# Attention pipeline rework: per-unit PSUM slots, packed probability tiles, the causal mask moved to the Pool engine after the exponential, and early loads reordered

A Trainium2 kernel in raw Bass, reviewed for correctness before it was run.

## The reference

~~~python
import numpy as np
import jax
import jax.numpy as jnp
def _softmax(x, axis=-1):
    return jax.nn.softmax(x, axis=axis)
def _gelu(x):
    return jax.nn.gelu(x, approximate=True)
def _silu(x):
    return jax.nn.silu(x)
def _sigmoid(x):
    return jax.nn.sigmoid(x)
def _layernorm(x, axis=-1, eps=1e-05):
    m = jnp.mean(x, axis=axis, keepdims=True)
    v = jnp.var(x, axis=axis, keepdims=True)
    return (x - m) / jnp.sqrt(v + eps)
def _scatter_add(tgt, idx, src, axis=0):
    return tgt.at[idx].add(src)
def _segment_sum(src, seg, n):
    return jax.ops.segment_sum(src, seg, n)
kernel_name = 'mk_seq_postln_d1_jaxref_r4_2e2900'
def setup_inputs(seed: int=0):
    np.random.seed(seed)
    _w = jnp.asarray
    def _L0_attn_setup():
        import jax, jax.numpy as jnp
        import numpy as np
        D_MODEL = 256
        N_HEADS = 16
        D_K = D_MODEL // N_HEADS
        D_V = D_MODEL // N_HEADS
        key = jax.random.key(seed)
        ks = jax.random.split(key, 9)
        B, S = (4, 512)
        s = 1.0 / np.sqrt(D_MODEL)
        return {'x': jax.random.normal(ks[0], (B, S, D_MODEL), dtype=jnp.float32), 'w_q': jax.random.uniform(ks[1], (D_MODEL, N_HEADS * D_K), jnp.float32, -s, s), 'b_q': jax.random.uniform(ks[2], (N_HEADS * D_K,), jnp.float32, -s, s), 'w_k': jax.random.uniform(ks[3], (D_MODEL, N_HEADS * D_K), jnp.float32, -s, s), 'b_k': jax.random.uniform(ks[4], (N_HEADS * D_K,), jnp.float32, -s, s), 'w_v': jax.random.uniform(ks[5], (D_MODEL, N_HEADS * D_V), jnp.float32, -s, s), 'b_v': jax.random.uniform(ks[6], (N_HEADS * D_V,), jnp.float32, -s, s), 'w_o': jax.random.uniform(ks[7], (N_HEADS * D_V, D_MODEL), jnp.float32, -s, s), 'b_o': jax.random.uniform(ks[8], (D_MODEL,), jnp.float32, -s, s)}
    _L0_attn_in = _L0_attn_setup()
    def _L0_ffn_setup():
        import jax, jax.numpy as jnp
        import numpy as np
        B, T, C, I, E = (4, 512, 256, 704, 7)
        def _swiglu(h, w1, w2, w3):
            return jax.nn.silu(h @ w1.T) * (h @ w3.T) @ w2.T
        key = jax.random.key(seed)
        ks = jax.random.split(key, 9)
        sc_c = 1.0 / np.sqrt(C)
        sc_i = 1.0 / np.sqrt(I)
        return {'x': jax.random.normal(ks[0], (B, T, C), jnp.float32), 'router_w': jax.random.normal(ks[1], (E, C), jnp.float32) * sc_c, 'routing_bias': jnp.zeros((E,), jnp.float32), 'sw1': jax.random.normal(ks[2], (I, C), jnp.float32) * sc_c, 'sw2': jax.random.normal(ks[3], (C, I), jnp.float32) * sc_i, 'sw3': jax.random.normal(ks[4], (I, C), jnp.float32) * sc_c, 'ew1': jax.random.normal(ks[5], (E, I, C), jnp.float32) * sc_c, 'ew2': jax.random.normal(ks[6], (E, C, I), jnp.float32) * sc_i, 'ew3': jax.random.normal(ks[7], (E, I, C), jnp.float32) * sc_c}
    _L0_ffn_in = _L0_ffn_setup()
    _d = {'L0_attn_x': _L0_attn_in['x'], 'L0_attn_w_q': _L0_attn_in['w_q'], 'L0_attn_b_q': _L0_attn_in['b_q'], 'L0_attn_w_k': _L0_attn_in['w_k'], 'L0_attn_b_k': _L0_attn_in['b_k'], 'L0_attn_w_v': _L0_attn_in['w_v'], 'L0_attn_b_v': _L0_attn_in['b_v'], 'L0_attn_w_o': _L0_attn_in['w_o'], 'L0_attn_b_o': _L0_attn_in['b_o'], 'L0_ffn_router_w': _L0_ffn_in['router_w'], 'L0_ffn_routing_bias': _L0_ffn_in['routing_bias'], 'L0_ffn_sw1': _L0_ffn_in['sw1'], 'L0_ffn_sw2': _L0_ffn_in['sw2'], 'L0_ffn_sw3': _L0_ffn_in['sw3'], 'L0_ffn_ew1': _L0_ffn_in['ew1'], 'L0_ffn_ew2': _L0_ffn_in['ew2'], 'L0_ffn_ew3': _L0_ffn_in['ew3']}
    _x0 = _d['L0_attn_x']
    _d['L0_attn_x'] = jax.random.normal(jax.random.fold_in(jax.random.key(seed), 1), (8, 512, 256), dtype=_x0.dtype)
    del _x0
    return _d
def reference(L0_attn_x, L0_attn_w_q, L0_attn_b_q, L0_attn_w_k, L0_attn_b_k, L0_attn_w_v, L0_attn_b_v, L0_attn_w_o, L0_attn_b_o, L0_ffn_router_w, L0_ffn_routing_bias, L0_ffn_sw1, L0_ffn_sw2, L0_ffn_sw3, L0_ffn_ew1, L0_ffn_ew2, L0_ffn_ew3):
    def _L0_attn_ref(x, w_q, b_q, w_k, b_k, w_v, b_v, w_o, b_o):
        import jax, jax.numpy as jnp
        import numpy as np
        D_MODEL = 256
        N_HEADS = 16
        D_K = D_MODEL // N_HEADS
        D_V = D_MODEL // N_HEADS
        B, S, _ = x.shape
        def split_heads(t, d):
            return t.reshape(B, S, N_HEADS, d).transpose(0, 2, 1, 3)
        q = split_heads(x @ w_q + b_q, D_K)
        k = split_heads(x @ w_k + b_k, D_K)
        v = split_heads(x @ w_v + b_v, D_V)
        scale = 1.0 / jnp.sqrt(jnp.asarray(D_K, x.dtype))
        scores = jnp.einsum('bhsd,bhtd->bhst', q, k) * scale
        causal = jnp.triu(jnp.ones((S, S), dtype=bool), k=1)
        scores = jnp.where(causal, -jnp.inf, scores)
        attn = jax.nn.softmax(scores, axis=-1)
        out = jnp.einsum('bhst,bhtd->bhsd', attn, v)
        out = out.transpose(0, 2, 1, 3).reshape(B, S, N_HEADS * D_V)
        return out @ w_o + b_o
    def _L0_ffn_ref(x, router_w, routing_bias, sw1, sw2, sw3, ew1, ew2, ew3):
        import jax, jax.numpy as jnp
        import numpy as np
        B, T, C, I, E = (4, 512, 256, 704, 7)
        def _swiglu(h, w1, w2, w3):
            return jax.nn.silu(h @ w1.T) * (h @ w3.T) @ w2.T
        b, t, c = x.shape
        shared_out = _swiglu(x, sw1, sw2, sw3)
        logits = jnp.clip(x @ router_w.T + routing_bias, -50.0, 50.0)
        probs = jax.nn.sigmoid(logits)
        num_switched = 1
        topk_probs, topk_idx = jax.lax.top_k(probs, num_switched)
        topk_probs = jnp.clip(topk_probs, 1e-08, 1.0 - 1e-08)
        xf = x.reshape(-1, c)
        sel = topk_idx.reshape(-1)
        p = topk_probs.reshape(-1)
        switched = jnp.zeros_like(xf)
        n_experts = ew1.shape[0]
        for e in range(n_experts):
            y = _swiglu(xf, ew1[e], ew2[e], ew3[e])
            w = jnp.where(sel == e, p, 0.0)
            switched = switched + w[:, None] * y
        switched = switched.reshape(b, t, c)
        total_weight = 0.5 + topk_probs.sum(axis=-1)
        total_weight = jnp.clip(total_weight[..., None] + 1e-08, 0.5, 2.0)
        return 0.5 / total_weight * shared_out + switched / total_weight
    x = L0_attn_x
    x = _layernorm(x + _L0_attn_ref(x, L0_attn_w_q, L0_attn_b_q, L0_attn_w_k, L0_attn_b_k, L0_attn_w_v, L0_attn_b_v, L0_attn_w_o, L0_attn_b_o), axis=-1)
    x = _layernorm(x + _L0_ffn_ref(x, L0_ffn_router_w, L0_ffn_routing_bias, L0_ffn_sw1, L0_ffn_sw2, L0_ffn_sw3, L0_ffn_ew1, L0_ffn_ew2, L0_ffn_ew3), axis=-1)
    return x
_drawn_inputs = setup_inputs
def setup_inputs(seed=0):
    import zlib
    import numpy as np
    out = dict(_drawn_inputs(seed))
    spreads = {'L0_ffn_routing_bias': (0.0, 0.1)}
    factors = {'L0_attn_b_q': 5.827, 'L0_attn_b_k': 8.0}
    for name, (base, spread) in spreads.items():
        noise = np.random.default_rng([zlib.crc32(name.encode()), seed]).standard_normal(out[name].shape)
        drawn = base * np.exp(spread * noise) if base else spread * noise
        out[name] = jnp.asarray(drawn.astype(out[name].dtype))
    for name, factor in factors.items():
        out[name] = (out[name] * factor).astype(out[name].dtype)
    return out
~~~

## The kernel before

This version passed the check below.

Parts that the change does not touch are left out, as marked.

~~~python
from contextlib import ExitStack
import concourse.bass as bass
from concourse import mybir
ALU = mybir.AluOpType
ACT = mybir.ActivationFunctionType
AX_X = mybir.AxisListType.X
F32 = mybir.dt.float32
BF16 = mybir.dt.bfloat16
I32 = mybir.dt.int32
U32 = mybir.dt.uint32
P = 128
B, S, D = 8, 512, 256
H, DH = 16, 16
TOK = B * S
TT = TOK // P
NT = S // P
KD = D // P
QH = 4
NQ = H // QH
QUADS = B * NQ
I, E = 704, 7
NW = E + 1
UP = 2 * I
KI = -(-I // P)
LAST = I - (KI - 1) * P
UPW, DNW = KD * UP, KI * D
SLOT = UPW + DNW
PIECE = I // 2
RT = TT + E
SORTED = RT * P
SCALE = 0.25
EPS = 1e-5
MASKED = -1e30
K_PARTS = (0, 0, 1, 1, 0, 2)
Q_PARTS = (0, 1, 0, 1, 2, 0)
NP_ = len(K_PARTS)
SR = NP_ * DH
SM = SR + 3
def wait(eng, sem, count):
    if not isinstance(count, int) or count > 0:
        eng.wait_ge(sem, count)
def block_kernel(nc, x, w_qkv, b_qk, b_v, w_o, b_o, w_r, b_r, w_sets, out):
    with ExitStack() as ctx:
        def sb(name, shape, dt=F32):
            return ctx.enter_context(nc.sbuf_tensor(name, shape, dt))
        def sem(name):
            return ctx.enter_context(nc.semaphore(name))
        qk_parts = nc.dram_tensor("qk_parts", [2, 3, QUADS * QH * DH, S], BF16, kind="Internal").ap()
        rows_in = nc.dram_tensor("rows_in", [TOK + SORTED, D], F32, kind="Internal").ap()
        rows_out = nc.dram_tensor("rows_out", [TOK + SORTED, D], F32, kind="Internal").ap()
        weights = sb("weights", [P, NW * SLOT])
        res = sb("res", [P, TT, D])
        work = sb("work", [P, 6144])
        EARLY = 4
        place = [EARLY * SLOT]
        def carve(words):
            at = place[0]
            place[0] += words
            assert place[0] <= NW * SLOT
            return weights[:, at:at + words]
        v_all = carve(B * NT * D).rearrange("p (b n c) -> p b n c", b=B, n=NT)
        shared_at = place[0]
        x_in = [carve(NT * D).rearrange("p (n c) -> p n c", n=NT) for _ in range(2)]
        xT = [carve(KD * S).rearrange("p (k n) -> p k n", k=KD) for _ in range(2)]
        qk32 = [carve(S) for _ in range(2)]
# ... lines 66 to 68 left out
        place[0] = shared_at
        q_st = [carve(QH * S // 2).bitcast(BF16).rearrange("p (h n) -> p h n", h=QH) for _ in range(NQ)]
        k_st = [carve(QH * S // 2).bitcast(BF16).rearrange("p (h n) -> p h n", h=QH) for _ in range(NQ)]
        place[0] = EARLY * SLOT
        RING = 4
        att_in = [carve(D) for _ in range(RING)]
        attT = [carve(D).rearrange("p (k n) -> p k n", k=KD) for _ in range(RING)]
        x_res = [carve(D) for _ in range(RING)]
        xb = [carve(D) for _ in range(RING)]
        hid = [carve(D) for _ in range(RING)]
        x1 = [carve(D) for _ in range(RING)]
        x1T = [carve(D).rearrange("p (k n) -> p k n", k=KD) for _ in range(RING)]
        y_own = weights[:, 0:TT * D].rearrange("p (t c) -> p t c", t=TT)
        probs = work[:, 0:4096].rearrange("p (j h n) -> p j h n", j=2, h=QH)
        o_sb = work[:, 4096:4608]
        v_ext = [work[:, 4608 + 512 * i:5120 + 512 * i].rearrange("p (n h d) -> p n h d", n=NT, h=QH) for i in range(2)]
        f_x = [work[:, 256 * i:256 * (i + 1)] for i in range(2)]
        f_xT = [work[:, 512 + 256 * i:768 + 256 * i].rearrange("p (k n) -> p k n", k=KD) for i in range(2)]
        f_s = work[:, 1024:1024 + I]
        f_h = [work[:, 1728 + I * i:1728 + I * (i + 1)] for i in range(2)]
        f_hT = [work[:, 3136 + KI * P * i:3136 + KI * P * (i + 1)].rearrange("p (k n) -> p k n", k=KI) for i in range(2)]
        f_y = [work[:, 4672 + 256 * i:4928 + 256 * i] for i in range(2)]
        ident = sb("ident", [P, P])
        ident_bf = sb("ident_bf", [P, P], BF16)
        zeros = sb("zeros", [P, D])
        ones = sb("ones", [P, P])
        mask_q = sb("mask_q", [P, P], BF16)
        mask_k = sb("mask_k", [P, P], BF16)
        before = sb("before", [P, P], BF16)
        ones_bf = sb("ones_bf", [P, P], BF16)
        bqk = sb("bqk", [P, 4])
        bv = sb("bv", [P, D])
        bo = sb("bo", [P, D])
        wo = sb("wo", [P, KD, D])
        wr = sb("wr", [P, KD, E])
        br = sb("br", [P, E])
        negmax = [sb(f"negmax{i}", [P, QH * NT]) for i in range(2)]
        m_rest = sb("m_rest", [P, QH * NT])
        m_parts = sb("m_parts", [P, P], BF16)
        m_rows = sb("m_rows", [3 * QH * NT, P], BF16)
        rden = sb("rden", [P, NT * QH])
        stats = [sb(f"stats{i}", [P, 8]) for i in range(RING)]
        std = [sb(f"std{i}", [P, 1]) for i in range(RING)]
        eps = sb("eps", [P, 1])
        rstd = [sb(f"rstd{i}", [P, 1]) for i in range(RING)]
        TE = TT * E
        grid = lambda t: t.rearrange("p (t e) -> p t e", t=TT)
# ... lines 116 to 128 left out
        ps = ctx.enter_context(nc.psum_tensor("ps", [P, 8, 512], F32))
# ... lines 130 to 143 left out
        parts_stored = [sem(f"parts_stored{i}") for i in range(2)]
        stack_loaded = [sem(f"stack_loaded{i}") for i in range(NQ)]
        ones_rows = sem("ones_rows")
        max_scored = sem("max_scored")
        max_found = sem("max_found")
        m_step = sem("m_step")
        m_split = sem("m_split")
        m_turned = sem("m_turned")
        m_copied = sem("m_copied")
        m_placed = sem("m_placed")
        scored = sem("scored")
        exped = sem("exped")
        v_ready = sem("v_ready")
        pv_done = sem("pv_done")
        o_copied = sem("o_copied")
        o_turned = sem("o_turned")
        rden_made = sem("rden_made")
        att_kept = sem("att_kept")
        w_loaded = [sem(f"w_loaded{i}") for i in range(2)]
        zero_rows = sem("zero_rows")
        x_res_in = [sem(f"x_res_in{i}") for i in range(RING)]
        att_staged = sem("att_staged")
# ... lines 166 to 200 left out
        y_stored = [sem(f"y_stored{i}") for i in range(2)]
        gathered = [sem(f"gathered{i}") for i in range(RING)]
        ysh_in = [sem(f"ysh_in{i}") for i in range(RING)]
        shared_added = sem("shared_added")
        fin_made = sem("fin_made")
        out_stored = [sem(f"out_stored{i}") for i in range(RING)]
        qk_rows = QH * DH
        qk_store = qk_parts.rearrange("w t r n -> w r t n")
        block = ctx.enter_context(nc.Block())
        U = 2 * NT
        STEPS = NQ * U
        M_TURN, S_LAG = 9, 12
        PV_LAG, O_COPY, O_TURN = S_LAG + 3, S_LAG + 10, S_LAG + 11
        def item(b, s, lag):
            d, n = divmod(s - lag, STEPS)
            if isinstance(b, int) and not 0 <= b + d < B:
                return None
            if lag == 0 and d < 0:
                return None
            return b + d, n
        CT = 8
        PROJ_LAG, NORM_LAG, STORE_LAG, X1_LAG, LOGIT_LAG = 1, 2, 3, 4, 5
        def tile_rounds(eng, body):
            def one(b):
                for s in range(CT):
                    def at(lag, b=b, s=s):
                        d, n = divmod(s - lag, CT)
                        if isinstance(b, int) and not 0 <= b + d < TT // CT:
                            return None
                        return (b + d) * CT + n, n, b + d
# ... lines 231 to 235 left out
        FT = TT + RT
        UP_LAG, DOWN_LAG = 1, 2
        STEADY = 4
# ... lines 239 to 256 left out
        def final_rounds(eng, body):
            for r in range(RING):
                body(r, r, 0)
            with eng.Fori(1, TT // RING) as i:
                for r in range(RING):
                    body(RING * i + r, r, i)
        def rounds(eng, body):
            def one(b):
                for s in range(STEPS):
# ... lines 266 to 271 left out
        def _(sp):
            for dst, src in ((bqk, b_qk), (bv, b_v), (bo, b_o), (br, b_r)):
                sp.dma_start(dst[:], src).then_inc(consts_in, 16)
            sp.dma_start(wo[:], w_o).then_inc(consts_in, 16)
            sp.dma_start(wr[:], w_r).then_inc(consts_in, 16)
            sp.dma_start(wqkv, w_qkv).then_inc(wqkv_in, 16)
            sp.wait_ge(pool_step, 5)
            sp.dma_start(rows_in[TOK:TOK + SORTED].rearrange("(t p) c -> p t c", p=P),
                         zeros[:].unsqueeze(1).broadcast_to([P, RT, D])).then_inc(zero_rows, 16)
            def proj_batch(i, par):
                b = 2 * i + par
                wait(sp, x_turned, b - 1)
                sp.dma_start(x_in[par], x[bass.ds(b * NT, NT)].rearrange("n p c -> p n c")).then_inc(x_loaded[par], 16)
            def store_batch(b):
                for m in range(4):
# ... lines 287 to 298 left out
            def load_stack(b, q):
                wait(sp, scored, U * (NQ * b + q - NQ + 1))
                for t in range(NP_):
                    for side, st, which in ((0, q_st, Q_PARTS), (1, k_st, K_PARTS)):
# ... lines 303 to 305 left out
            def place_max(b, q):
                sp.wait_ge(m_copied, NQ * b + q + 1)
                sp.dma_start(q_st[q][SR:SM].rearrange("p h n -> p (h n)"), m_rows[:]).then_inc(m_placed, 16)
            for i in range(2):
                sp.wait_ge(parts_stored[i], 16 * 2 * B)
# ... lines 311 to 325 left out
            def residual(at):
# ... lines 327 to 331 left out
                if t := at(STORE_LAG):
                    T, n, _ = t
                    sp.wait_ge(x1_made, T + 1)
                    sp.dma_start(rows_in[bass.ds(T * P, P)], x1[n % RING]).then_inc(x1_stored[n % RING], 16)
            tile_rounds(sp, residual)
            for r in range(RING):
                sp.wait_ge(x1_stored[r], 16 * TT // RING)
            def expert(s, par, shared):
                if inside(s, 0):
                    if isinstance(s, int) and s == TT:
                        sp.wait_ge(scattered, 16 * TT)
                    wait(sp, fx_turned, s - 1)
                    sp.dma_start(f_x[par], rows_in[bass.ds(s * P, P)]).then_inc(fx_loaded[par], 16)
                if inside(s, DOWN_LAG + 1):
                    t = s - DOWN_LAG - 1
                    sp.wait_ge(y_copied, t + 1)
                    sp.dma_start(rows_out[bass.ds(t * P, P)], f_y[1 - par]).then_inc(y_stored[1 - par], 16)
            ffn_steps(sp, expert, DOWN_LAG + 1)
            sp.wait_ge(h_turned, FT)
            def final(T, r, i):
                wait(sp, shared_added, T - RING + 1)
                sp.dma_start(x_res[r], rows_out[bass.ds(T * P, P)]).then_inc(ysh_in[r], 16)
            def final_store(T, r, i):
                sp.wait_ge(fin_made, T + 1)
                sp.dma_start(out[bass.ds(T * P, P)], x1[r]).then_inc(out_stored[r], 16)
            for r in range(RING):
                final(r, r, 0)
# ... lines 359 to 367 left out
        def _(pool):
            pool.memset(zeros[:], 0.0).then_inc(pool_step, 1)
            pool.memset(ones[:], 1.0).then_inc(pool_step, 1)
            pool.memset(ones_bf[:], 1.0).then_inc(pool_step, 1)
            pool.memset(m_parts[:], 0.0).then_inc(pool_step, 1)
            pool.memset(eps[:], EPS).then_inc(pool_step, 1)
            pool.wait_ge(pool_step, 5)
            z = zeros[:, 0:P]
            for dst in (ident, ident_bf):
                pool.affine_select(dst[:], z, [[-1, P]], ALU.not_equal, 1.0, 0, 1).then_inc(consts_made, 1)
            pool.affine_select(mask_q[:], z, [[-1, P]], ALU.is_ge, MASKED, 0, 1).then_inc(consts_made, 1)
            pool.affine_select(mask_k[:], z, [[1, P]], ALU.is_ge, MASKED, 0, -1).then_inc(consts_made, 1)
            pool.affine_select(before[:], ones[:], [[1, P]], ALU.is_gt, 0.0, 0, -1).then_inc(consts_made, 1)
            def middle(b):
                for m in range(4):
                    pool.wait_ge(rest_made, 4 * b + m + 1)
                    pool.tensor_tensor(parts[m % 2][:, 1], rest[m % 2], zeros[:, 0:1].broadcast_to([P, S]),
                                       ALU.add).then_inc(mid_made, 1)
            with pool.Fori(0, B) as b:
                middle(b)
            def attend(b):
                for q in range(NQ):
                    g = NQ * b + q
                    wait(pool, pv_done, NT * (g - 1) + 2 if not isinstance(g, int) or g > 1 else 0)
                    pool.wait_ge(v_kept, 2 * B)
                    pool.tensor_copy(v_ext[q % 2][:, :, :, 0:DH],
                                     v_all[:, bass.ds(b, 1), :, q * QH * DH:(q + 1) * QH * DH]
                                     .rearrange("p o n (h d) -> p (o n) h d", h=QH)).then_inc(v_ready, 1)
                    pool.wait_ge(max_found, U * (g + 1))
                    wait(pool, m_turned, g)
                    n = QH * NT
                    nm = negmax[q % 2]
                    none = zeros[:, 0:n]
                    pool.tensor_tensor(m_parts[:, 0:n], nm[:], none, ALU.add).then_inc(m_step, 1)
                    pool.wait_ge(m_step, 3 * g + 1)
                    pool.tensor_tensor(m_rest[:], nm[:], m_parts[:, 0:n], ALU.subtract).then_inc(m_step, 1)
                    pool.wait_ge(m_step, 3 * g + 2)
                    pool.tensor_tensor(m_parts[:, n:2 * n], m_rest[:], none, ALU.add).then_inc(m_step, 1)
                    pool.wait_ge(m_step, 3 * g + 3)
                    pool.tensor_tensor(m_parts[:, 2 * n:3 * n], m_rest[:], m_parts[:, n:2 * n],
                                       ALU.subtract).then_inc(m_split, 1)
            attend(0)
            with pool.Fori(1, B) as b:
                attend(b)
            pool.wait_ge(att_kept, QUADS)
            def residual(at):
                kept, new = at(STORE_LAG), at(0)
                if kept:
                    pool.wait_ge(x1_made, kept[0] + 1)
                if new:
                    T, n, b = new
                    r = n % RING
                    wait(pool, att_turned, T - RING + 1)
                    wait(pool, sum_made, T - RING + 1)
                    pool.wait_ge(x_res_in[r], 16 * (b * (CT // RING) + n // RING + 1))
                    pool.tensor_tensor(xb[r], x_res[r], bo[:], ALU.add).then_inc(xb_made, 1)
                    pool.tensor_copy(att_in[r], res[:, bass.ds(T, 1)].rearrange("p o c -> p (o c)")).then_inc(att_staged, 1)
                if kept:
                    T, n, _ = kept
                    pool.tensor_copy(res[:, bass.ds(T, 1)].rearrange("p o c -> p (o c)"), x1[n % RING]).then_inc(x1_kept, 1)
            tile_rounds(pool, residual)
            pool.iota(route[3], [[0, TT], [-1, E]], E + 1, 0, allow_small_or_imprecise_dtypes=True).then_inc(iotas_made, 1)
            pool.iota(step128, [[0, E], [P, TT]], 0, 0, allow_small_or_imprecise_dtypes=True).then_inc(iotas_made, 1)
            pool.iota(tile_no, [[1, RT], [0, E]], 0, 0, allow_small_or_imprecise_dtypes=True).then_inc(iotas_made, 1)
            pool.wait_ge(zero_rows, 16)
            pool.wait_ge(routed, 1)
            pool.wait_ge(x1_kept, TT)
            for T in range(TT):
                pool.indirect_dma_start(rows_in, bass.IndirectOffsetOnAxis(ap=pos[:, T:T + 1], axis=0),
                                        res[:, T], None).then_inc(scattered, 16)
            for i in range(2):
                pool.wait_ge(y_stored[i], 16 * ((FT + 1 - i) // 2))
            for T in range(TT):
                wait(pool, gathered[T % RING], 16 * (T // RING))
                pool.indirect_dma_start(y_own[:, T], None, rows_out,
                                        bass.IndirectOffsetOnAxis(ap=pos[:, T:T + 1], axis=0)
                                        ).then_inc(gathered[T % RING], 16)
        @block.scalar
        def _(act):
            for e in range(EARLY):
                act.dma_start(weights[:, e * SLOT:(e + 1) * SLOT], w_sets[e]).then_inc(w_loaded[0], 16)
            act.sem_inc(exped, 2)
            act.sem_inc(o_copied, 1)
            act.wait_ge(consts_in, 16 * 6)
            def project(i, par):
                b = 2 * i + par
                act.wait_ge(x_turned, b + 1)
                wait(act, v_projected, b - 1)
                for k in range(KD):
                    act.activation(xT[par][:, k], ps[:, k], ACT.Copy).then_inc(xT_copied, 1)
                for m in range(4):
                    n = 4 * b + m
                    act.wait_ge(qk_projected, n + 1)
                    wait(act, rest_made, n - 1)
                    act.activation(qk32[m % 2], ps[:, 2 + m], ACT.Identity, bias=bqk[:, m:m + 1]).then_inc(qk_read, 1)
                    if not isinstance(b, int) or n >= 2:
                        wait(act, parts_stored[m % 2], 16 * (2 * b + m // 2))
                    act.activation(parts[m % 2][:, 0], ps[:, 2 + m], ACT.Identity,
                                   bias=bqk[:, m:m + 1]).then_inc(qk_read, 1)
            project(0, 0)
            project(0, 1)
            with act.Fori(1, B // 2) as i:
                project(i, 0)
                project(i, 1)
            def step(b, s):
                if (t := item(b, s, O_COPY)) and t[1] % U == 0:
                    g = NQ * t[0] + t[1] // U
                    act.wait_ge(pv_done, NT * (g + 1) + 2)
                    act.wait_ge(o_turned, g + 1)
                    act.activation(o_sb, ps[:, 6], ACT.Copy).then_inc(o_copied, 1)
                if (t := item(b, s, S_LAG)):
                    g, u = NQ * t[0] + t[1] // U, t[1] % U
                    j, pair = u // 2, u % 2
                    act.wait_ge(scored, U * g + u + 1)
                    act.wait_ge(pv_done, NT * g + j + 1)
                    n = S - j * P
                    act.activation(probs[:, j % 2, 2 * pair:2 * pair + 2, 0:n],
                                   ps[:, 2 + 2 * (u % 2):4 + 2 * (u % 2), 0:n], ACT.Exp, scale=SCALE).then_inc(exped, 1)
                if (t := item(b, s, M_TURN)) and t[1] % U == 0:
                    g = NQ * t[0] + t[1] // U
                    act.wait_ge(m_turned, g + 1)
                    wait(act, m_placed, 16 * g)
                    n = 3 * QH * NT
                    act.activation(m_rows[:], ps[0:n, 7, 0:P // 2].bitcast(BF16), ACT.Copy).then_inc(m_copied, 1)
            rounds(act, step)
            def residual(at):
                if t := at(0):
# ... lines 495 to 546 left out
        def _(v):
            v.wait_ge(consts_in, 16 * 6)
            def project(b):
                for m in range(4):
# ... lines 551 to 557 left out
                v.wait_ge(v_projected, b + 1)
                dst = v_all[:, bass.ds(b, 1)].rearrange("p o (a n) c -> p (o a) n c", a=2)
                for a in range(2):
                    v.tensor_tensor(dst[:, a], ps[:, 6 + a].rearrange("p (n c) -> p n c", n=2),
                                    bv[:].unsqueeze(1).broadcast_to([P, 2, D]), ALU.add).then_inc(v_kept, 1)
            project(0)
            with v.Fori(1, B) as b:
                project(b)
            for i in range(2):
                v.wait_ge(parts_stored[i], 16 * 2 * B)
            v.wait_ge(v_projected, B)
            for q in range(NQ):
                v.memset(k_st[q][SR:SM], 1.0).then_inc(ones_rows, 1)
            for i in range(2):
                v.memset(v_ext[i][:, :, :, DH:2 * DH], 1.0).then_inc(ones_rows, 1)
            def step(b, s):
                if (t := item(b, s, 0)):
                    g, u = NQ * t[0] + t[1] // U, t[1] % U
                    i, pair = u // 2, u % 2
                    q = t[1] // U
                    v.wait_ge(max_scored, U * g + u + 1)
                    if u == 0:
                        wait(v, m_split, g - 1)
                    nm = negmax[q % 2][:].rearrange("p (h t) -> p h t", h=QH)
                    v.tensor_reduce(nm[:, 2 * pair:2 * pair + 2, i:i + 1], ps[:, 0:2, 0:(i + 1) * P], AX_X, ALU.max,
                                    negate=True).then_inc(max_found, 1)
                if (t := item(b, s, O_TURN + 1)) and t[1] % U == 0:
                    bb, q = t[0], t[1] // U
                    g = NQ * bb + q
                    v.wait_ge(o_turned, g + 2)
                    o = ps[:, 7].rearrange("p (t h d) -> p t h d", t=NT, h=QH)
                    v.reciprocal(rden[:].rearrange("p (t h) -> p t h", t=NT), o[:, :, :, DH]).then_inc(rden_made, 1)
                    v.wait_ge(rden_made, g + 1)
                    dst = res[:, bass.ds(NT * bb, NT), q * QH * DH:(q + 1) * QH * DH]
                    v.tensor_tensor(dst.rearrange("p t (h d) -> p t h d", h=QH), o[:, :, :, 0:DH],
                                    rden[:].rearrange("p (t h) -> p t h", t=NT).unsqueeze(3)
                                    .broadcast_to([P, NT, QH, DH]), ALU.mult).then_inc(att_kept, 1)
            rounds(v, step)
            v.wait_ge(consts_in, 16 * 6)
            def residual(at):
                new, old = at(PROJ_LAG), at(NORM_LAG)
                if old:
                    v.wait_ge(stats_made, old[0] + 1)
                if new:
                    T, n, _ = new
                    v.wait_ge(out_projected, T + 1)
                    v.wait_ge(xb_made, T + 1)
                    v.tensor_tensor(hid[n % RING], ps[:, 2 + n % 2, 0:D], xb[n % RING], ALU.add).then_inc(sum_made, 1)
                if old:
                    st = stats[old[1] % RING]
# ... lines 608 to 634 left out
            link(v.tensor_tensor(r0, ps[:, 6, 0:TE].rearrange("p (t e) -> p t e", t=TT), over_t(br[:]), ALU.add))
            v.tensor_scalar(r1, r0, 50.0, -50.0, ALU.min, ALU.max).then_inc(logits_clipped, 1)
            v.wait_ge(probs_made, 1)
            v.wait_ge(iotas_made, 3)
# ... lines 639 to 665 left out
            link(v.tensor_reduce(tile_e[:], tile_ge[:, :, 0:E - 1], AX_X, ALU.add))
            v.tensor_scalar(tile_expert[:], tile_e[:], 1.0, None, ALU.add).then_inc(routed, 1)
            def expert(s, par, shared):
                if inside(s, DOWN_LAG):
# ... lines 670 to 690 left out
            def final(T, r, i):
# ... lines 692 to 695 left out
                v.scalar_tensor_tensor(xb[r], x_res[r], share[:, bass.ds(T, 1)], tile_of(res, T), ALU.mult, ALU.add
                                       ).then_inc(shared_added, 1)
                if not first:
                    v.bn_aggr(stats[last][:, 6:8], stats[last][:, 0:6]).then_inc(var_made, 1)
                v.wait_ge(shared_added, T + 1)
                v.wait_ge(gathered[r], 16 * (i + 1))
                v.scalar_tensor_tensor(hid[r], tile_of(y_own, T), gate[:, bass.ds(T, 1)], xb[r], ALU.mult, ALU.add
                                       ).then_inc(sum_made, 1)
                v.wait_ge(sum_made, TT + T + 1)
                v.bn_stats(stats[r][:, 0:6], hid[r]).then_inc(stats_made, 1)
                if not first:
                    normalize(T - 1, last, i if r else i - 1)
            final_rounds(v, final)
            v.wait_ge(stats_made, 2 * TT)
            v.bn_aggr(stats[RING - 1][:, 6:8], stats[RING - 1][:, 0:6]).then_inc(var_made, 1)
            normalize(TT - 1, RING - 1, TT // RING - 1)
        @block.tensor
        def _(pe):
            pe.sem_inc(pv_done, 2)
            pe.sem_inc(o_turned, 1)
            pe.wait_ge(consts_made, 5)
            pe.wait_ge(consts_in, 16 * 6)
            pe.wait_ge(wqkv_in, 16)
            def project(i, par):
                b = 2 * i + par
                pe.wait_ge(x_loaded[par], 16 * (i + 1))
                wait(pe, xT_copied, KD * b)
                for k in range(KD):
                    for n in range(NT):
                        mm = pe.transpose(ps[:, k, n * P:(n + 1) * P], x_in[par][:, n, k * P:(k + 1) * P], ident[:])
                mm.then_inc(x_turned, 1)
                pe.wait_ge(xT_copied, KD * (b + 1))
                for m in range(4):
                    wait(pe, qk_read, 2 * (4 * b + m - 3))
                    for k in range(KD):
                        mm = pe.matmul(ps[:, 2 + m], wqkv[:, k, m * P:(m + 1) * P], xT[par][:, k],
                                       start=k == 0, stop=k == KD - 1)
                    mm.then_inc(qk_projected, 1)
                wait(pe, v_kept, 2 * b)
                for n in range(NT):
                    for k in range(KD):
                        mm = pe.matmul(ps[:, 6 + n // 2, (n % 2) * D:(n % 2 + 1) * D], xT[par][:, k, n * P:(n + 1) * P],
                                       wqkv[:, k, 2 * D:3 * D], start=k == 0, stop=k == KD - 1)
                mm.then_inc(v_projected, 1)
            project(0, 0)
            project(0, 1)
            with pe.Fori(1, B // 2) as i:
                project(i, 0)
                project(i, 1)
            pe.wait_ge(v_kept, 2 * B)
            pe.wait_ge(qk_read, 8 * B)
            pe.wait_ge(ones_rows, NQ + 2)
            def step(b, s):
                if (t := item(b, s, 0)):
                    g, q, u = NQ * t[0] + t[1] // U, t[1] // U, t[1] % U
                    i, pair = u // 2, u % 2
                    if u == 0:
                        pe.wait_ge(stack_loaded[q], 16 * 2 * NP_ * (t[0] + 1))
                    wait(pe, max_found, U * g + u)
                    n = (i + 1) * P
                    for a in range(2):
                        h = 2 * pair + a
                        pe.matmul(ps[:, a, 0:n], q_st[q][0:SR, h, i * P:n], k_st[q][0:SR, h, 0:n], start=True, stop=False)
                        mm = pe.matmul(ps[:, a, i * P:n], ident_bf[:], mask_q[:], start=False, stop=True)
                    mm.then_inc(max_scored, 1)
                if (t := item(b, s, S_LAG)):
                    g, q, u = NQ * t[0] + t[1] // U, t[1] // U, t[1] % U
                    j, pair = u // 2, u % 2
                    if u == 0:
                        pe.wait_ge(m_placed, 16 * (g + 1))
                    pe.wait_ge(exped, U * g + u + 1)
                    n = S - j * P
                    for a in range(2):
                        h = 2 * pair + a
                        dst = ps[:, 2 + 2 * (u % 2) + a]
                        pe.matmul(dst[:, 0:n], k_st[q][0:SM, h, j * P:(j + 1) * P], q_st[q][0:SM, h, j * P:S],
                                  start=True, stop=False)
                        mm = pe.matmul(dst[:, 0:P], ident_bf[:], mask_k[:], start=False, stop=True)
                    mm.then_inc(scored, 1)
                if (t := item(b, s, PV_LAG)) and t[1] % 2 == 0:
                    g, q, j = NQ * t[0] + t[1] // U, t[1] // U, t[1] % U // 2
                    pe.wait_ge(exped, U * g + 2 * j + 4)
                    if j == 0:
                        pe.wait_ge(v_ready, g + 1)
                        pe.wait_ge(o_copied, g + 1)
                    for h in range(QH):
                        mm = pe.matmul(ps[32 * h:32 * h + 32, 6, j * P:S], v_ext[q % 2][:, j, h],
                                       probs[:, j % 2, h, 0:S - j * P], start=j == 0, stop=j == NT - 1)
                    mm.then_inc(pv_done, 1)
                if (t := item(b, s, M_TURN)) and t[1] % U == 0:
                    g = NQ * t[0] + t[1] // U
                    pe.wait_ge(m_split, g + 1)
                    wait(pe, att_kept, g - 1)
                    pe.transpose(ps[:, 7, 0:P // 2].bitcast(BF16), m_parts[:], ident_bf[:]).then_inc(m_turned, 1)
                if (t := item(b, s, O_TURN)) and t[1] % U == 0:
                    g = NQ * t[0] + t[1] // U
                    pe.wait_ge(o_copied, g + 2)
                    wait(pe, att_kept, g)
                    pe.wait_ge(m_copied, min(g + 2, QUADS) if isinstance(g, int) else g + 2)
                    for n in range(NT):
                        mm = pe.transpose(ps[:, 7, n * P:(n + 1) * P], o_sb[:, n * P:(n + 1) * P], ident[:])
                    mm.then_inc(o_turned, 1)
            rounds(pe, step)
            pe.wait_ge(att_kept, QUADS)
            def residual(at):
                if t := at(0):
# ... lines 802 to 804 left out
                    for k in range(KD):
                        mm = pe.transpose(ps[:, n % 2, k * P:(k + 1) * P], att_in[n % RING][:, k * P:(k + 1) * P], ident[:])
                    mm.then_inc(att_turned, 1)
                if t := at(PROJ_LAG):
                    T, n, _ = t
                    pe.wait_ge(attT_copied, T + 1)
                    wait(pe, sum_made, T - 1)
                    for k in range(KD):
                        mm = pe.matmul(ps[:, 2 + n % 2, 0:D], attT[n % RING][:, k], wo[:, k], start=k == 0, stop=k == KD - 1)
                    mm.then_inc(out_projected, 1)
                if t := at(X1_LAG):
                    T, n, _ = t
                    pe.wait_ge(x1_made, T + 1)
                    wait(pe, x1T_copied, T - 1)
                    for k in range(KD):
                        mm = pe.transpose(ps[:, 4 + n % 2, k * P:(k + 1) * P], x1[n % RING][:, k * P:(k + 1) * P], ident[:])
                    mm.then_inc(x1_turned, 1)
                if t := at(LOGIT_LAG):
                    T, n, _ = t
                    pe.wait_ge(x1T_copied, T + 1)
                    for k in range(KD):
                        mm = pe.matmul(ps[:, 6, bass.ds(T * E, E)], x1T[n % RING][:, k], wr[:, k], start=k == 0, stop=k == KD - 1)
                    mm.then_inc(logits_made, 1)
            tile_rounds(pe, residual)
            def rank_tokens():
                pe.wait_ge(onehot_made, 1)
                pe.matmul(ps[:, 0, 0:TE], before[:], onehot_bf, start=True, stop=False)
                for T in range(TT - 1):
                    left = TT - 1 - T
                    pe.matmul(ps[:, 0, (T + 1) * E:TE].rearrange("p (t e) -> p t e", t=left), ones_bf[:],
                              onehot_bf[:, T * E:(T + 1) * E].unsqueeze(1).broadcast_to([P, left, E]),
                              start=False, stop=T == TT - 2)
                pe.matmul(ps[:, 1, 0:TE], ones_bf[:], onehot_bf, start=True, stop=True).then_inc(counted, 1)
            rank_tokens()
            pe.wait_ge(routed, 1)
            pe.wait_ge(w_loaded[0], 16 * EARLY)
            def expert(s, par, shared):
                if isinstance(s, int) and s == TT:
                    pe.wait_ge(w_loaded[1], 16 * (NW - EARLY))
                if inside(s, 0):
                    pe.wait_ge(fx_loaded[par], 8 * (s - par) + 16)
                    wait(pe, fxT_copied, s)
                    for k in range(KD):
                        mm = pe.transpose(ps[:, 0, k * P:(k + 1) * P], f_x[par][:, k * P:(k + 1) * P], ident[:])
                    mm.then_inc(fx_turned, 1)
                if inside(s, DOWN_LAG):
                    t = s - DOWN_LAG
# ... lines 852 to 854 left out
                    for k in range(KI):
                        n = P if k < KI - 1 else LAST
                        mm = pe.transpose(ps[0:n, 5 + k // 4, k % 4 * P:(k % 4 + 1) * P], f_h[par][:, k * P:k * P + n], ident[:])
                    mm.then_inc(h_turned, 1)
                if inside(s, UP_LAG):
                    t = s - UP_LAG
# ... lines 861 to 864 left out
                    for half, bank, read, made in ((0, 1, silu_made, gate_up), (1, 3, h_made, lin_up)):
                        wait(pe, read, t)
                        for k in range(KD):
                            for a in range(2):
                                mm = pe.matmul(ps[:, bank + a, 0:PIECE], f_xT[1 - par][:, k],
                                               weights[:, bass.ds(at + k * UP + half * I + a * PIECE, PIECE)],
                                               start=k == 0, stop=k == KD - 1)
                        mm.then_inc(made, 1)
                if inside(s, DOWN_LAG):
                    t = s - DOWN_LAG
# ... lines 875 to 880 left out
                    for k in range(KI):
                        n = P if k < KI - 1 else LAST
                        mm = pe.matmul(ps[:, 7, 0:D], f_hT[par][0:n, k], weights[0:n, bass.ds(at + UPW + k * D, D)],
                                       start=k == 0, stop=k == KI - 1)
                    mm.then_inc(y_made, 1)
            ffn_steps(pe, expert, DOWN_LAG)
def kernel(**inputs):
# ... lines 888 to 917 left out
    for name, t in laid.items():
        arrays[f"in_{name}"] = np.ascontiguousarray(t)
        args[name] = nc.dram_tensor(f"in_{name}", t.shape, mb.dt.float32, kind="ExternalInput").ap()
    out = nc.dram_tensor("out_rows", (TOK, D), mb.dt.float32, kind="ExternalOutput").ap()
# ... lines 922 to 925 left out
~~~

## The change

The attention stage is cut into twelve units per head group, each filling at most one PSUM bank. The max scores and the final scores each rotate through three banks. Probabilities get one packed buffer per key block. The diagonal block is zeroed by a Pool `affine_select` after the exponential, which removes a mask matmul per head from the score path. Pool work joins the same step schedule as the other engines, and the early expert weights are loaded only after the first two input batches have arrived.

~~~diff
--- before.py
+++ after.py
@@ -49,9 +49,9 @@
         rows_in = nc.dram_tensor("rows_in", [TOK + SORTED, D], F32, kind="Internal").ap()
         rows_out = nc.dram_tensor("rows_out", [TOK + SORTED, D], F32, kind="Internal").ap()
         weights = sb("weights", [P, NW * SLOT])
         res = sb("res", [P, TT, D])
-        work = sb("work", [P, 6144])
+        work = sb("work", [P, 6656])
         EARLY = 4
         place = [EARLY * SLOT]
         def carve(words):
             at = place[0]
@@ -78,11 +78,12 @@
         hid = [carve(D) for _ in range(RING)]
         x1 = [carve(D) for _ in range(RING)]
         x1T = [carve(D).rearrange("p (k n) -> p k n", k=KD) for _ in range(RING)]
         y_own = weights[:, 0:TT * D].rearrange("p (t c) -> p t c", t=TT)
-        probs = work[:, 0:4096].rearrange("p (j h n) -> p j h n", j=2, h=QH)
-        o_sb = work[:, 4096:4608]
-        v_ext = [work[:, 4608 + 512 * i:5120 + 512 * i].rearrange("p (n h d) -> p n h d", n=NT, h=QH) for i in range(2)]
+        p_at = [QH * (j * S - P * j * (j - 1) // 2) for j in range(NT + 1)]
+        probs = [work[:, p_at[j]:p_at[j + 1]].rearrange("p (h n) -> p h n", h=QH) for j in range(NT)]
+        o_sb = work[:, 5120:5632]
+        v_ext = [work[:, 5632 + 512 * i:6144 + 512 * i].rearrange("p (n h d) -> p n h d", n=NT, h=QH) for i in range(2)]
         f_x = [work[:, 256 * i:256 * (i + 1)] for i in range(2)]
         f_xT = [work[:, 512 + 256 * i:768 + 256 * i].rearrange("p (k n) -> p k n", k=KD) for i in range(2)]
         f_s = work[:, 1024:1024 + I]
         f_h = [work[:, 1728 + I * i:1728 + I * (i + 1)] for i in range(2)]
@@ -92,9 +93,8 @@
         ident_bf = sb("ident_bf", [P, P], BF16)
         zeros = sb("zeros", [P, D])
         ones = sb("ones", [P, P])
         mask_q = sb("mask_q", [P, P], BF16)
-        mask_k = sb("mask_k", [P, P], BF16)
         before = sb("before", [P, P], BF16)
         ones_bf = sb("ones_bf", [P, P], BF16)
         bqk = sb("bqk", [P, 4])
         bv = sb("bv", [P, D])
@@ -102,8 +102,9 @@
         wo = sb("wo", [P, KD, D])
         wr = sb("wr", [P, KD, E])
         br = sb("br", [P, E])
         negmax = [sb(f"negmax{i}", [P, QH * NT]) for i in range(2)]
+        idle = sb("idle", [P, 1])
         m_rest = sb("m_rest", [P, QH * NT])
         m_parts = sb("m_parts", [P, P], BF16)
         m_rows = sb("m_rows", [3 * QH * NT, P], BF16)
         rden = sb("rden", [P, NT * QH])
@@ -152,8 +153,9 @@
         m_copied = sem("m_copied")
         m_placed = sem("m_placed")
         scored = sem("scored")
         exped = sem("exped")
+        masked = sem("masked")
         v_ready = sem("v_ready")
         pv_done = sem("pv_done")
         o_copied = sem("o_copied")
         o_turned = sem("o_turned")
@@ -206,12 +208,17 @@
         out_stored = [sem(f"out_stored{i}") for i in range(RING)]
         qk_rows = QH * DH
         qk_store = qk_parts.rearrange("w t r n -> w r t n")
         block = ctx.enter_context(nc.Block())
-        U = 2 * NT
+        M_UNITS = [(i, h, n) for i in range(NT) for n in (2 if i < NT // 2 else 1,) for h in range(0, QH, n)]
+        S_UNITS = [(j, h, n) for j in range(NT) for n in (1 if j < NT // 2 else 2,) for h in range(0, QH, n)]
+        U = len(M_UNITS)
+        SLOTS = 3
         STEPS = NQ * U
-        M_TURN, S_LAG = 9, 12
-        PV_LAG, O_COPY, O_TURN = S_LAG + 3, S_LAG + 10, S_LAG + 11
+        assert STEPS % SLOTS == 0
+        S_LAST = {max(u for u in range(U) if S_UNITS[u][0] == j): j for j in range(NT)}
+        M_TURN, S_LAG, V_LAG = 17, 22, 16
+        PV_LAG, O_COPY, O_TURN = S_LAG + 3, S_LAG + 15, S_LAG + 16
         def item(b, s, lag):
             d, n = divmod(s - lag, STEPS)
             if isinstance(b, int) and not 0 <= b + d < B:
                 return None
@@ -375,25 +382,32 @@
             z = zeros[:, 0:P]
             for dst in (ident, ident_bf):
                 pool.affine_select(dst[:], z, [[-1, P]], ALU.not_equal, 1.0, 0, 1).then_inc(consts_made, 1)
             pool.affine_select(mask_q[:], z, [[-1, P]], ALU.is_ge, MASKED, 0, 1).then_inc(consts_made, 1)
-            pool.affine_select(mask_k[:], z, [[1, P]], ALU.is_ge, MASKED, 0, -1).then_inc(consts_made, 1)
             pool.affine_select(before[:], ones[:], [[1, P]], ALU.is_gt, 0.0, 0, -1).then_inc(consts_made, 1)
             def middle(b):
                 for m in range(4):
                     pool.wait_ge(rest_made, 4 * b + m + 1)
                     pool.tensor_tensor(parts[m % 2][:, 1], rest[m % 2], zeros[:, 0:1].broadcast_to([P, S]),
                                        ALU.add).then_inc(mid_made, 1)
             with pool.Fori(0, B) as b:
                 middle(b)
-            def attend(b):
-                for q in range(NQ):
-                    g = NQ * b + q
-                    wait(pool, pv_done, NT * (g - 1) + 2 if not isinstance(g, int) or g > 1 else 0)
+            def attend(b, s):
+                if (t := item(b, s, V_LAG)) and t[1] % U == 0:
+                    g, q = NQ * t[0] + t[1] // U, t[1] // U
+                    wait(pool, pv_done, NT * g if not isinstance(g, int) or g > 1 else 0)
                     pool.wait_ge(v_kept, 2 * B)
                     pool.tensor_copy(v_ext[q % 2][:, :, :, 0:DH],
-                                     v_all[:, bass.ds(b, 1), :, q * QH * DH:(q + 1) * QH * DH]
+                                     v_all[:, bass.ds(t[0], 1), :, q * QH * DH:(q + 1) * QH * DH]
                                      .rearrange("p o n (h d) -> p (o n) h d", h=QH)).then_inc(v_ready, 1)
+                if (t := item(b, s, S_LAG)) and t[1] % U in S_LAST:
+                    g, j = NQ * t[0] + t[1] // U, S_LAST[t[1] % U]
+                    pool.wait_ge(exped, U * g + t[1] % U + 1 + SLOTS)
+                    pool.tensor_tensor(idle[:], zeros[:, 0:1], zeros[:, 0:1], ALU.add)
+                    diagonal = probs[j][:, :, 0:P]
+                    pool.affine_select(diagonal, diagonal, [[0, QH], [1, P]], ALU.is_ge, 0.0, 0, -1).then_inc(masked, 1)
+                if (t := item(b, s, U - 1)) and t[1] % U == 0:
+                    g, q = NQ * t[0] + t[1] // U, t[1] // U
                     pool.wait_ge(max_found, U * (g + 1))
                     wait(pool, m_turned, g)
                     n = QH * NT
                     nm = negmax[q % 2]
@@ -405,11 +419,9 @@
                     pool.tensor_tensor(m_parts[:, n:2 * n], m_rest[:], none, ALU.add).then_inc(m_step, 1)
                     pool.wait_ge(m_step, 3 * g + 3)
                     pool.tensor_tensor(m_parts[:, 2 * n:3 * n], m_rest[:], m_parts[:, n:2 * n],
                                        ALU.subtract).then_inc(m_split, 1)
-            attend(0)
-            with pool.Fori(1, B) as b:
-                attend(b)
+            rounds(pool, attend)
             pool.wait_ge(att_kept, QUADS)
             def residual(at):
                 kept, new = at(STORE_LAG), at(0)
                 if kept:
@@ -443,13 +455,15 @@
                                         bass.IndirectOffsetOnAxis(ap=pos[:, T:T + 1], axis=0)
                                         ).then_inc(gathered[T % RING], 16)
         @block.scalar
         def _(act):
+            act.sem_inc(exped, SLOTS)
+            act.sem_inc(o_copied, 1)
+            act.wait_ge(consts_in, 16 * 6)
+            for i in range(2):
+                act.wait_ge(x_loaded[i], 16)
             for e in range(EARLY):
                 act.dma_start(weights[:, e * SLOT:(e + 1) * SLOT], w_sets[e]).then_inc(w_loaded[0], 16)
-            act.sem_inc(exped, 2)
-            act.sem_inc(o_copied, 1)
-            act.wait_ge(consts_in, 16 * 6)
             def project(i, par):
                 b = 2 * i + par
                 act.wait_ge(x_turned, b + 1)
                 wait(act, v_projected, b - 1)
@@ -471,19 +485,19 @@
                 project(i, 1)
             def step(b, s):
                 if (t := item(b, s, O_COPY)) and t[1] % U == 0:
                     g = NQ * t[0] + t[1] // U
-                    act.wait_ge(pv_done, NT * (g + 1) + 2)
+                    act.wait_ge(pv_done, NT * (g + 2))
                     act.wait_ge(o_turned, g + 1)
                     act.activation(o_sb, ps[:, 6], ACT.Copy).then_inc(o_copied, 1)
                 if (t := item(b, s, S_LAG)):
                     g, u = NQ * t[0] + t[1] // U, t[1] % U
-                    j, pair = u // 2, u % 2
+                    j, h, n = S_UNITS[u]
+                    w = S - j * P
                     act.wait_ge(scored, U * g + u + 1)
                     act.wait_ge(pv_done, NT * g + j + 1)
-                    n = S - j * P
-                    act.activation(probs[:, j % 2, 2 * pair:2 * pair + 2, 0:n],
-                                   ps[:, 2 + 2 * (u % 2):4 + 2 * (u % 2), 0:n], ACT.Exp, scale=SCALE).then_inc(exped, 1)
+                    act.activation(probs[j][:, h:h + n], ps[:, 3 + t[1] % SLOTS, 0:n * w].rearrange("p (h n) -> p h n", h=n),
+                                   ACT.Exp, scale=SCALE).then_inc(exped, 1)
                 if (t := item(b, s, M_TURN)) and t[1] % U == 0:
                     g = NQ * t[0] + t[1] // U
                     act.wait_ge(m_turned, g + 1)
                     wait(act, m_placed, 16 * g)
@@ -571,17 +585,17 @@
             for i in range(2):
                 v.memset(v_ext[i][:, :, :, DH:2 * DH], 1.0).then_inc(ones_rows, 1)
             def step(b, s):
                 if (t := item(b, s, 0)):
-                    g, u = NQ * t[0] + t[1] // U, t[1] % U
-                    i, pair = u // 2, u % 2
-                    q = t[1] // U
+                    g, q, u = NQ * t[0] + t[1] // U, t[1] // U, t[1] % U
+                    i, h, n = M_UNITS[u]
+                    w = (i + 1) * P
                     v.wait_ge(max_scored, U * g + u + 1)
                     if u == 0:
                         wait(v, m_split, g - 1)
                     nm = negmax[q % 2][:].rearrange("p (h t) -> p h t", h=QH)
-                    v.tensor_reduce(nm[:, 2 * pair:2 * pair + 2, i:i + 1], ps[:, 0:2, 0:(i + 1) * P], AX_X, ALU.max,
-                                    negate=True).then_inc(max_found, 1)
+                    v.tensor_reduce(nm[:, h:h + n, i:i + 1], ps[:, t[1] % SLOTS, 0:n * w].rearrange("p (h n) -> p h n", h=n),
+                                    AX_X, ALU.max, negate=True).then_inc(max_found, 1)
                 if (t := item(b, s, O_TURN + 1)) and t[1] % U == 0:
                     bb, q = t[0], t[1] // U
                     g = NQ * bb + q
                     v.wait_ge(o_turned, g + 2)
@@ -710,11 +724,11 @@
             v.bn_aggr(stats[RING - 1][:, 6:8], stats[RING - 1][:, 0:6]).then_inc(var_made, 1)
             normalize(TT - 1, RING - 1, TT // RING - 1)
         @block.tensor
         def _(pe):
-            pe.sem_inc(pv_done, 2)
+            pe.sem_inc(pv_done, NT)
             pe.sem_inc(o_turned, 1)
-            pe.wait_ge(consts_made, 5)
+            pe.wait_ge(consts_made, 4)
             pe.wait_ge(consts_in, 16 * 6)
             pe.wait_ge(wqkv_in, 16)
             def project(i, par):
                 b = 2 * i + par
@@ -747,41 +761,39 @@
             pe.wait_ge(ones_rows, NQ + 2)
             def step(b, s):
                 if (t := item(b, s, 0)):
                     g, q, u = NQ * t[0] + t[1] // U, t[1] // U, t[1] % U
-                    i, pair = u // 2, u % 2
+                    i, h0, n = M_UNITS[u]
+                    w = (i + 1) * P
                     if u == 0:
                         pe.wait_ge(stack_loaded[q], 16 * 2 * NP_ * (t[0] + 1))
-                    wait(pe, max_found, U * g + u)
-                    n = (i + 1) * P
-                    for a in range(2):
-                        h = 2 * pair + a
-                        pe.matmul(ps[:, a, 0:n], q_st[q][0:SR, h, i * P:n], k_st[q][0:SR, h, 0:n], start=True, stop=False)
-                        mm = pe.matmul(ps[:, a, i * P:n], ident_bf[:], mask_q[:], start=False, stop=True)
+                    if not isinstance(g, int) or U * g + u >= SLOTS:
+                        pe.wait_ge(max_found, U * g + u + 1 - SLOTS)
+                    for a in range(n):
+                        dst = ps[:, t[1] % SLOTS, a * w:(a + 1) * w]
+                        pe.matmul(dst, q_st[q][0:SR, h0 + a, i * P:w], k_st[q][0:SR, h0 + a, 0:w], start=True, stop=False)
+                        mm = pe.matmul(dst[:, i * P:w], ident_bf[:], mask_q[:], start=False, stop=True)
                     mm.then_inc(max_scored, 1)
                 if (t := item(b, s, S_LAG)):
                     g, q, u = NQ * t[0] + t[1] // U, t[1] // U, t[1] % U
-                    j, pair = u // 2, u % 2
+                    j, h0, n = S_UNITS[u]
+                    w = S - j * P
                     if u == 0:
                         pe.wait_ge(m_placed, 16 * (g + 1))
                     pe.wait_ge(exped, U * g + u + 1)
-                    n = S - j * P
-                    for a in range(2):
-                        h = 2 * pair + a
-                        dst = ps[:, 2 + 2 * (u % 2) + a]
-                        pe.matmul(dst[:, 0:n], k_st[q][0:SM, h, j * P:(j + 1) * P], q_st[q][0:SM, h, j * P:S],
-                                  start=True, stop=False)
-                        mm = pe.matmul(dst[:, 0:P], ident_bf[:], mask_k[:], start=False, stop=True)
+                    for a in range(n):
+                        mm = pe.matmul(ps[:, 3 + t[1] % SLOTS, a * w:(a + 1) * w], k_st[q][0:SM, h0 + a, j * P:(j + 1) * P],
+                                       q_st[q][0:SM, h0 + a, j * P:S], start=True, stop=True)
                     mm.then_inc(scored, 1)
-                if (t := item(b, s, PV_LAG)) and t[1] % 2 == 0:
-                    g, q, j = NQ * t[0] + t[1] // U, t[1] // U, t[1] % U // 2
-                    pe.wait_ge(exped, U * g + 2 * j + 4)
+                if (t := item(b, s, PV_LAG)) and t[1] % U in S_LAST:
+                    g, q, j = NQ * t[0] + t[1] // U, t[1] // U, S_LAST[t[1] % U]
+                    pe.wait_ge(masked, NT * g + j + 1)
                     if j == 0:
                         pe.wait_ge(v_ready, g + 1)
                         pe.wait_ge(o_copied, g + 1)
                     for h in range(QH):
                         mm = pe.matmul(ps[32 * h:32 * h + 32, 6, j * P:S], v_ext[q % 2][:, j, h],
-                                       probs[:, j % 2, h, 0:S - j * P], start=j == 0, stop=j == NT - 1)
+                                       probs[j][:, h], start=j == 0, stop=j == NT - 1)
                     mm.then_inc(pv_done, 1)
                 if (t := item(b, s, M_TURN)) and t[1] % U == 0:
                     g = NQ * t[0] + t[1] // U
                     pe.wait_ge(m_split, g + 1)
~~~

## The check

The check is the build for the chip, then a run in the instruction-level simulator with its race detector on. The run must end, and the outputs must be finite and agree with the reference within bounds. The ways it can end:

A. it passes
B. a data race: two accesses to the same memory (SBUF, PSUM or DRAM) that nothing orders, a PSUM bank conflict among them
C. a semaphore race: a wait that different increments can meet, or an increment or clear that is not ordered with a wait and can change what the wait sees
D. deadlock or hang: instructions wait on each other for ever, whether the build finds the cycle, the simulator stops, or the run times out
E. NaN or inf turns up in an output or on the way
F. wrong values: finite, but they differ from the reference by more than the check allows
G. a read of memory that was never written or still holds another tile's data, or an access out of bounds
H. the build refuses the kernel: no space, an operand or instruction that the hardware rules do not allow, or a check of the builder such as low-precision accumulation
I. the chip stops the program with an error

## The review, before the run

**Unit tables.** `M_UNITS` gives 2+2+4+4 = 12 units and `S_UNITS` gives 4+4+2+2 = 12. So `U` = 12, `STEPS` = 48, and 48 % 3 = 0. The widths `n*w` are 256, 512, 384, 512 for max and 512, 384, 512, 256 for scores, so each fits one bank. `S_LAST` is {3:0, 7:1, 9:2, 11:3}.

**Layout of `work`.** `p_at` is 0, 2048, 3584, 4608, 5120. `o_sb` ends at 5632 and the two `v_ext` at 6144 and 6656. FFN views end at 5184 and are used only after attention.

**Max banks 0–2.** Unit G waits `max_found` ≥ G-2, so unit G-3, the last user of its bank, has been reduced. With two heads in a bank, the second `start=True` clears bits only after the first head's mask matmul has accumulated. The V projection already packs two groups per bank this way. The first three units rely on the `qk_read` and `xT_copied` waits.

**Score banks 3–5.** `exped` starts at 3, so `U * g + u + 1` means unit G-3 has been read. These groups do not accumulate.

**Probabilities.** ACT writes `probs[j]` after `pv_done` ≥ 4g+j+1. With the initial 4, that is PV(g-1, j). Pool waits `U * g + t[1] % U + 1 + SLOTS`, so the last unit of block j is complete. PE waits `masked` ≥ `NT * g + j + 1`. That chain orders exp, mask, PV and the next exp.

**Banks 6 and 7.** `o_copied` and `pv_done` at `NT * (g + 2)` cover a whole group in bank 6. In bank 7 the order is M_TURN(g+1) at 12g+29, O_TURN(g) at 12g+38, M_TURN(g+2) at 12g+41. The waits `m_copied` ≥ g+2 and `att_kept` ≥ g-1 match it, and the `min` covers the tail.

**v_ext.** V(g) at step 12g+16 needs PV(g-2, 3) at 12g+12. `pv_done` ≥ 4g with the initial 4 is exactly that.

**Deadlock.** On a common step clock every wait looks back, or to the same step in a legal order:
- split at 12g+11
- turn at 12g+17
- scores from 12g+22
- masks at +25, +29, +31, +33
- PV at +28, +32, +34, +36
- copy at +37, turn at +38, normalise at +39

All lags are below 48, so a final round at b = B drains them. The old order of maximum placement against stack loading holds because the lags stay between the same multiples of `U`. ACT's new `x_loaded` waits need SP to issue both first loads before any store. `wait(sp, x_turned, b - 1)` allows that, but the calling lines are not shown.

**Semaphores.** `consts_made` now gets four increments and PE waits for four. Each changed counter has one incrementing engine. A second load on an `x_loaded` counter follows PE's wait on the first.

**Mask and numerics.** `[[0, QH], [1, P]]` with multiplier -1 keeps query ≥ key, the same predicate as the old `mask_k`. Unmasked scores above the causal maximum now reach Exp. With these weights the scaled scores have a spread well below 1, so Exp stays far from overflow. The select then replaces those entries with 0.

**Doubtful places.** `idle` is rewritten by Pool with no semaphore between consecutive writes. Nobody reads it, each Q7 core owns its partitions, and the value is constant, but a strict detector could object to the write after write.

SBUF is tight. `weights`, `res` and `work` take 198,656 bytes per partition and the visible small tensors about 8.2 KB. The Trainium skill's SBUF page gives about 208 KiB usable, which leaves about 6 KB for routing tensors whose declarations are omitted. `work` grew by 2 KB while dropping `mask_k` returned 256 bytes. This deserves the least trust, because the omitted lines decide it.

Chances: A 75%, B 8%, C 2%, D 4%, E 1%, F 2%, G 1%, H 6%, I 1%.

Forecast: A

## The result

The version failed with a data race.

~~~text
RaceCondition: Single-core race (core 0)
WRITE(idle) without proper synchronization with prior op WRITE(idle) which is Pool instruction #67, but this WRITE is only synchronized with Pool instructions through #65.
Prior Instruction I-1003 :  PL TensorTensor wait:S[exped]>=11 out=[dt.float32@idle_set:[[1, 128], [1, 1]]] in=[dt.float32@zeros_set:[[256, 128], [1, 1]], dt.float32@zeros_set:[[256, 128], [1, 1]]] op=AluOpType.add 
Current Instruction I-1006 :  PL TensorTensor wait:S[exped]>=13 out=[dt.float32@idle_set:[[1, 128], [1, 1]]] in=[dt.float32@zeros_set:[[256, 128], [1, 1]], dt.float32@zeros_set:[[256, 128], [1, 1]]] op=AluOpType.add 
~~~

## The repair

A later version passed the same check. Against the failing version:

~~~diff
--- before.py
+++ after.py
@@ -395,18 +395,19 @@
                 if (t := item(b, s, V_LAG)) and t[1] % U == 0:
                     g, q = NQ * t[0] + t[1] // U, t[1] // U
                     wait(pool, pv_done, NT * g if not isinstance(g, int) or g > 1 else 0)
                     pool.wait_ge(v_kept, 2 * B)
                     pool.tensor_copy(v_ext[q % 2][:, :, :, 0:DH],
                                      v_all[:, bass.ds(t[0], 1), :, q * QH * DH:(q + 1) * QH * DH]
                                      .rearrange("p o n (h d) -> p (o n) h d", h=QH)).then_inc(v_ready, 1)
                 if (t := item(b, s, S_LAG)) and t[1] % U in S_LAST:
                     g, j = NQ * t[0] + t[1] // U, S_LAST[t[1] % U]
+                    wait(pool, masked, NT * g + j)
                     pool.wait_ge(exped, U * g + t[1] % U + 1 + SLOTS)
                     pool.tensor_tensor(idle[:], zeros[:, 0:1], zeros[:, 0:1], ALU.add)
                     diagonal = probs[j][:, :, 0:P]
                     pool.affine_select(diagonal, diagonal, [[0, QH], [1, P]], ALU.is_ge, 0.0, 0, -1).then_inc(masked, 1)
                 if (t := item(b, s, U - 1)) and t[1] % U == 0:
                     g, q = NQ * t[0] + t[1] // U, t[1] // U
                     pool.wait_ge(max_found, U * (g + 1))
                     wait(pool, m_turned, g)
                     n = QH * NT
~~~

## Why

**The fault.** Pool writes the one-column tile `idle` before every diagonal mask:

`pool.tensor_tensor(idle[:], zeros[:, 0:1], zeros[:, 0:1], ALU.add)`

This instruction carries no increment. Its only wait is `pool.wait_ge(exped, U * g + t[1] % U + 1 + SLOTS)`, which names ACT's progress. No Pool wait names the earlier write of the same bytes.

**Which writes collide.** With `U` = 12 and `SLOTS` = 3 the wait value is 12g + u + 4. The printed 11 is g = 0, u = 7, and 13 is g = 0, u = 9. Since `S_LAST` is {3:0, 7:1, 9:2, 11:3}, these are the writes for key blocks j = 1 and j = 2 of the first head group.

**Why this pair and not the first.** The wait on `exped` can carry Pool's own progress back indirectly. The mask's `affine_select` increments `masked`, PE waits on `masked` before the probability-value matmul PV, PE later scores a unit, and ACT's exponential of that unit increments `exped`. Whether the chain closes depends on PE's code order, where scoring stands before PV within a step.

- j = 0 to j = 1: PE waits for `masked` ≥ 1 at step 25 + 3 = 28 and scores unit 7 at step 22 + 7 = 29. So `exped` ≥ 11 implies that the j = 0 mask is complete. The pair is ordered.
- j = 1 to j = 2: PE scores unit 9 at step 31, but waits for `masked` ≥ 2 only at 25 + 7 = 32. So `exped` ≥ 13 says nothing of the j = 1 mask, nor of the `idle` write before it. The pair is unordered.
- j = 2 to j = 3: unit 11 is scored at step 33 and the wait for `masked` ≥ 3 is at step 34. The same gap exists, though the run stopped before it.
- j = 3 to the next group's j = 0: the wait for `masked` is at step 36 and the scoring at step 37. The pair is ordered.

PV trails scoring by three steps, so only masks at least four steps apart are ordered this way. The masks fall at 25, 29, 31 and 33.

**The tool's numbers.** Pool's order up to the earlier write of the pair is: j = 0 `idle`, j = 0 mask, the `v_ext` copy for g = 1 (step 28), j = 1 `idle` (step 29). If the last is #67, the mask for j = 0 is #65. That is exactly the last Pool instruction the chain above covers. The mapping of #65 is counted from the code and not printed by the tool.

**The repair.** The one added line, `wait(pool, masked, NT * g + j)`, makes Pool wait for the completion of the preceding mask. That mask stands after the preceding `idle` write in Pool's order, and the checker counts Pool instructions "through" a number, so both are covered. At g = 0, j = 0 the count is 0 and the helper emits nothing. For j = 2 and j = 3 the wait supplies the missing edge; for the other two it repeats an order already present. It cannot hang, because it waits only on Pool's own earlier instruction.

The line establishes a real order rather than disabling a check. The printed repair changes no other line, so the unit tables, bank slots, SBUF sizes, mask pattern and reordered weight loads needed no repair. The tables and lags matter only in deciding which pairs the indirect chain missed.

**Not settled.** Why `idle` exists is not shown. Deleting it, or giving each block its own column, might also remove the race; neither was run.

## On a chip

By the printed code and the Trainium skill's GPSIMD page, this pair of writes should not change the result. Both instructions store 0 + 0 to the same column, no printed line reads `idle`, and that page says each Q7 core serves the same 16 partitions of every instruction and starts the next after finishing its share. No run on a chip is shown.

## The review in hindsight

The review named the cause and chose another letter. It wrote that `idle` "is rewritten by Pool with no semaphore between consecutive writes" and that "a strict detector could object", then gave B only 8%. The argument offered against it, "Nobody reads it, each Q7 core owns its partitions, and the value is constant", bears on whether the result is right. It does not show that the writes are ordered, and the stated check runs a race detector.

The code hinted that program order on one engine was not taken as enough: Pool waits on its own `m_step` between the split instructions, and VectorE waits on its own `rden_made`, in both cases before a read of what was just written.

The review's own schedule held the decisive arithmetic: "masks at +25, +29, +31, +33" and "PV at +28, +32, +34, +36". Setting the scoring step of unit 9 (31) against the PV wait for block 1 (32) shows that `exped` cannot carry `masked` back. The suspicion was left as a general remark and not traced.

The place given the least trust, SBUF space, was no fault: the failing version reached the simulator, and the later version with the same allocations passed.

## What to carry to other kernels

When an instruction rewrites a scratch tile, even a dummy one that nobody reads, find the wait or explicit drain that orders it after the previous write, on the same engine too, TensorE's matmuls from one row tile apart. "Same value, never read" answers whether the result is right, not whether a race detector accepts it. If the order comes only through other engines, compare the step of the consumer's wait with the step of the work whose semaphore comes back, and their code order when the steps are equal, for every pair of trips. Blocks with uneven numbers of units can close that chain for some pairs and leave others open.
